# A change to a kernel

A Trainium2 kernel in raw Bass. Each change is traced through the code before it is run; then its result is given, and at the end why.

## The inputs

From the reference program:

~~~python
kernel_name = 'mk_seq_preln_d1_jaxref_r8_5f08cf'
~~~

The reference program's inputs, by name, type and shape:

~~~text
L0_attn_x: float32 [4, 1024, 128]
L0_attn_W_in: float32 [8, 16, 64]
L0_attn_conv_w: float32 [8, 32, 4]
L0_attn_conv_b: float32 [8, 32]
L0_attn_W_xp: float32 [8, 32, 33]
L0_attn_W_dt: float32 [8, 1, 32]
L0_attn_b_dt: float32 [8, 32]
L0_attn_A_log: float32 [8, 32, 16]
L0_attn_Dp: float32 [8, 32]
L0_attn_W_out: float32 [8, 32, 16]
L0_ffn_Wr: float32 [128, 8]
L0_ffn_br: float32 [8]
L0_ffn_W1: float32 [8, 128, 256]
L0_ffn_b1: float32 [8, 256]
L0_ffn_W2: float32 [8, 256, 128]
L0_ffn_b2: float32 [8, 128]
~~~

## The kernel

This version passes the check below. Parts that the changes do not touch are left out, as marked.

~~~python
from contextlib import ExitStack
import concourse.bass as bass
from concourse import mybir
F32 = mybir.dt.float32
BF16 = mybir.dt.bfloat16
ALU = mybir.AluOpType
ACT = mybir.ActivationFunctionType
AX_X = mybir.AxisListType.X
P = 128
H = 8
DH = P // H
NT, NS, NQ = 2, 4, 4
DI = NT * NS * NQ
DT = NS * NQ
N = 16
E = 8
HID = 256
TOK = 512
SEQ = 1024
TT = TOK // P
TAPS = 4
# ... lines 22 to 30 stand in the diff
K_ORD = K_HM2 + H
K_END = K_ORD + TT * E
C_CW, C_CB = 0, NT * TAPS
C_XP = C_CB + NT
C_BDT = C_XP + NT * XP
# ... lines 36 to 41 stand in the diff
    n_chunks = x.shape[0] // TOK
    n_pairs = n_chunks // 2
    ctx = ExitStack()
    with ctx:
        def sb(name, shape, dt=F32):
            return ctx.enter_context(nc.sbuf_tensor(name, shape, dt))
        def sem(name):
            return ctx.enter_context(nc.semaphore(name))
# ... lines 50 to 58 left out
        w1 = sb("w1", [P, E, HID])
        b1 = sb("b1", [P, E * 2])
        w2 = sb("w2", [P, E, 2, P])
        b2 = sb("b2", [E, P])
# ... lines 63 to 68 left out
        minus_half = sb("minus_half", [P, TT])
# ... lines 70 to 78 left out
        xc = sb("xc", [P, 2, NT, TOK])
# ... lines 80 to 82 left out
        val = sb("val", [P, 2, NT, TOK])
        pieces = sb("pieces", [P, 3, 2, NT, TOK], BF16)
# ... lines 85 to 90 left out
        yg = sb("yg", [P, NT, TOK])
        xres = sb("xres", [P, TT, P])
        x2 = sb("x2", [P, TT, P])
        st6c = sb("st6c", [P, TT, 6])
        mvc = sb("mvc", [P, TT, 2])
        varc = sb("varc", [P, TT])
        rstdc = sb("rstdc", [P, TT])
        xn2 = sb("xn2", [P, TT, P])
        xn2T = sb("xn2T", [P, TOK])
        lg = sb("lg", [P, TT, E])
# ... lines 101 to 105 left out
        both = sb("both", [P, TT, E])
        shifted = sb("shifted", [P, TT, E])
        expo = sb("expo", [P, TT, E])
        masked = sb("masked", [P, TT, E])
        total = sb("total", [P, TT])
        inv = sb("inv", [P, TT])
        gates = sb("gates", [P, TT, E])
        gT = sb("gT", [E, TOK])
        hid = sb("hid", [P, 2, 2, TOK])
        acc = sb("acc", [P, TT, P])
        ps_dt = [ctx.enter_context(nc.psum_tensor(f"ps_dt{i}", [P, TOK], F32)) for i in range(2)]
        ps_dx = [ctx.enter_context(nc.psum_tensor(f"ps_dx{i}", [P, TOK], F32)) for i in range(2)]
        ps_y = ctx.enter_context(nc.psum_tensor("ps_y", [P, TOK], F32))
        ps_a = ctx.enter_context(nc.psum_tensor("ps_a", [P, TOK], F32))
        ps_c = [ctx.enter_context(nc.psum_tensor(f"ps_c{i}", [P, TOK], F32)) for i in range(2)]
        ident = cst[:, K_ID:K_ID + P]
# ... lines 122 to 124 left out
        order = cst[:, K_ORD:K_ORD + TT * E].rearrange("p (t e) -> p t e", t=TT)
# ... lines 126 to 143 left out
        s_bc = sem("bc_ready")
        s_spa = sem("softplus_act")
        s_dt = sem("dt_ready")
        s_dx = sem("dtx_ready")
        s_pc = sem("pieces_act")
        s_re = sem("pieces_pool")
        s_sk = sem("stack_loaded")
# ... lines 151 to 163 left out
        s_st2 = sem("c_stats")
        s_rs2 = sem("c_rstd")
        s_xn2 = sem("c_normalized")
        s_t2 = sem("xn2_transposed")
        s_x2T = sem("xn2T_ready")
        s_lo = sem("router_full")
        s_rt = sem("routing_steps")
        s_ex = sem("router_exp")
# ... lines 172 to 178 stand in the diff
        s_ad = sem("expert_added")
        s_ao = sem("acc_parts")
        s_out = sem("out_stored")
        R_STEPS = 18
# ... lines 183 to 188 stand in the diff
            step(1, 0, None, 1)
            with eng.Fori(0, n_pairs - 1) as k:
                step(2 * k + 2, 2 * k + 1, 2 * k, 0)
                step(2 * k + 3, 2 * k + 2, 2 * k + 1, 1)
            step(None, n_chunks - 1, n_chunks - 2, 0)
            step(None, None, n_chunks - 1, 1)
        def nonneg(eng, s, value):
            if isinstance(value, int) and value <= 0:
                return
            eng.wait_ge(s, value)
        @block.sync
        def _(sp):
            sp.dma_start(cst[:, :], consts).then_inc(s_w1, 16)
            sp.dma_start(chn[:, :], chan).then_inc(s_w1, 16)
            sp.dma_start(win_c[:, :], w_in).then_inc(s_w1, 16)
            sp.dma_start(wdt_b[:, :], w_dt.partition_broadcast(P)).then_inc(s_w1, 16)
            sp.dma_start(alog[:, :], a_log).then_inc(s_w1, 16)
            sp.dma_start(w1[:, :, :], w_1.rearrange("e d h -> d e h")).then_inc(s_w2, 16)
            sp.dma_start(w2[:, :, :, :], w_2.rearrange("e (k h) d -> h e k d", h=P)).then_inc(s_w2, 16)
            sp.dma_start(wr[:, :], w_r).then_inc(s_w2, 16)
            sp.dma_start(br[:, :], b_r).then_inc(s_w2, 16)
            sp.dma_start(b1[:, :], b_1).then_inc(s_w2, 16)
            sp.dma_start(b2[:, :], b_2).then_inc(s_w2, 16)
            def load(dst, c, done):
                rows = x[bass.ds(c * TOK, TOK), :].rearrange("(t p) c -> p t c", p=P)
                sp.dma_start(dst[:, :, :], rows).then_inc(done, 16)
            def step(ca, cb, cc, par):
                if ca is not None:
# ... lines 217 to 225 stand in the diff
                if cc is not None:
                    sp.wait_ge(s_ad, 1 + E * (cc + 1))
                    rows = out[bass.ds(cc * TOK, TOK), :].rearrange("(t p) c -> p t c", p=P)
                    sp.dma_start(rows, acc[:, :, :]).then_inc(s_out, 16)
                    sp.wait_ge(s_out, 16 * (cc + 1))
                    if not (isinstance(cc, int) and cc == n_chunks - 1):
                        load(xres, cc + 1, s_xr)
                elif cb is not None:
# ... lines 234 to 236 left out
        def _(pool):
            def product(c, i, par):
                n = DI * c + i
                pool.wait_ge(s_h, n + 1)
                if i % NS == 0:
                    nonneg(pool, s_y, NR * c + i // NS - 1)
                if i == 0:
                    pool.wait_ge(s_bc, 2 * c + 2)
                pool.tensor_tensor(prod[:, n_mod(i), :], state[:, n_mod(i), :], bc[:, par, 1, :],
                                   ALU.mult).then_inc(s_pr, 1)
# ... lines 247 to 253 stand in the diff
                            g = i // NS
# ... lines 255 to 290 stand in the diff
                pool.tensor_tensor(yg[:, T, :], yg[:, T, :], sz[:, par, T, :], ALU.mult).then_inc(s_yg, 1)
            pool.wait_ge(s_sel, 1)
            steps(pool, step)
        @block.scalar
        def _(act):
            act.wait_ge(s_w1, 16 * SMALL)
            act.preload_act_table_set("natural_log_exp_and_others")
            act.activation(pos_a[:, :], alog[:, :], ACT.Exp).then_inc(s_apos, 1)
            def decays(c, i):
                n = DI * c + i
                T, q, s = channel(i)
                d = DT * T + NQ * s + q
                act.wait_ge(s_bdt, n + 1)
                nonneg(act, s_h, n - RING + 1)
                act.activation(decay[:, n_mod(i), :], ps_dt[i % 2][:, :], ACT.Exp,
                               scale=neg_a[:, d:d + 1]).then_inc(s_de, 1)
            def a_copy(dst, job, c, done):
                act.wait_ge(s_ta, 9 * c + job + 1)
                act.activation(dst, ps_a[:, :], ACT.Copy).then_inc(done, 1)
# ... lines 310 to 316 stand in the diff
                nonneg(act, s_dt, 2 * c + T)
                act.activation(soft[:, :], val[:, 0, T, :], ACT.Abs).then_inc(s_spa, 1)
                act.wait_ge(s_spa, 8 * c + 4 * T + 2)
                act.activation(soft[:, :], soft[:, :], ACT.Exp, scale=-1.0).then_inc(s_spa, 1)
                act.wait_ge(s_spa, 8 * c + 4 * T + 3)
                act.activation(soft[:, :], soft[:, :], ACT.Ln, bias=1.0).then_inc(s_spa, 1)
            def relu(c, e, half):
# ... lines 324 to 330 stand in the diff
                    nonneg(act, s_xn, TT * ca)
# ... lines 332 to 352 stand in the diff
                                    nonneg(act, s_yg, 2 * (ca - 1))
                                act.activation(sz[:, par, T, :], ps_a[:, :], ACT.Silu).then_inc(s_sz, 1)
# ... lines 355 to 398 stand in the diff
        def _(pe):
            pe.wait_ge(s_w1, 16 * SMALL)
            pe.wait_ge(s_sel, 1)
            pe.wait_ge(s_wmix, 1)
            def bcast(c, i, w, par):
                n = DI * c + i
                T, q, s = channel(i)
                if w == 0:
                    nonneg(pe, s_de, n - 1)
                    bank, done = ps_dt[i % 2], s_bdt
                else:
                    nonneg(pe, s_dr, n - 1)
                    bank, done = ps_dx[i % 2], s_bdx
                pe.matmul(bank[:, :], sel[:, q, :], stack[:, par, s, w, T, :],
                          start=True, stop=True).then_inc(done, 1)
            def y_group(c, g):
                q = g % NQ
                pe.wait_ge(s_pr, DI * c + NS * g + NS)
                if q == 0:
                    nonneg(pe, s_ys, 2 * c + g // NQ)
                for s in range(NS):
                    mm = pe.matmul(ps_y[32 * s:32 * s + 32, :], ysel[:, q, :], prod[:, n_mod(NS * g + s), :],
                                   start=(q == 0), stop=(q == NQ - 1))
                mm.then_inc(s_y, 1)
            def project(weights, rhs):
                for j, (a, b) in enumerate(zip(weights, rhs)):
# ... lines 425 to 552 stand in the diff
            wout2 = wout[:, :, :, :].rearrange("p t h i -> p t (h i)")
            steps(pe, step)
        @block.vector
        def _(dve):
            dve.wait_ge(s_w1, 16 * SMALL)
            dve.memset(ones[:, :], 1.0)
            dve.memset(minus_half[:, :], -0.5)
# ... lines 560 to 563 left out
            for T in range(NT):
# ... lines 565 to 568 left out
                for T2 in range(NT):
                    dve.scalar_tensor_tensor(
# ... lines 571 to 573 left out
                        op0=ALU.mult, op1=ALU.mult)
                last = dve.tensor_tensor(
                    wout[:, T, :, :],
                    chn[:, C_WO + T * DH:C_WO + (T + 1) * DH].unsqueeze(1).to_broadcast([P, H, DH]),
                    head_of_ch.unsqueeze(2).to_broadcast([P, H, DH]), ALU.mult)
            last.then_inc(s_wmix, 1)
            dve.wait_ge(s_apos, 1)
# ... lines 581 to 586 stand in the diff
                nonneg(dve, s_h, n - 3)
                dve.tensor_tensor(drive[:, i % 4, :], ps_dx[i % 2][:, :], bc[:, par, 0, :],
                                  ALU.mult).then_inc(s_dr, 1)
            def scan(c, i, par):
                n = DI * c + i
                dve.wait_ge(s_de, n + 1)
                dve.wait_ge(s_dr, n + 1)
                if i % NS == 0 and (i >= RING) == (par == 0):
# ... lines 595 to 602 left out
                dve.tensor_tensor_scan(state[:, n_mod(i), :], decay[:, n_mod(i), :], drive[:, i % 4, :],
                                       initial, ALU.mult, ALU.add).then_inc(s_h, 1)
            def carries(c, i):
                return half(c, NR) + i // NS + 1
            def half(c, per):
# ... lines 608 to 610 left out
            def stats(src, st, m, v, done, c, k):
# ... lines 612 to 617 left out
                if k == 2:
                    dve.wait_ge(done, 9 * c + 2 * TT)
                    dve.tensor_scalar(v[:, :], m[:, :, 1], EPS, None, ALU.add).then_inc(done, 1)
            def normalize(src, m, r, dst, done):
                for t in range(TT):
                    dve.tensor_scalar(dst[:, t, :], src[:, t, :], m[:, t, 0:1], r[:, t:t + 1],
                                      ALU.subtract, ALU.mult).then_inc(done, 1)
            def conv(c, k):
                for T in range(NT):
                    taps = chn[:, C_CW + TAPS * T + k:C_CW + TAPS * T + k + 1]
                    src = xin[:, T, k:k + TOK]
                    if k == 0:
                        dve.wait_ge(s_xin, 2 * c + T + 1)
                        if T == 0:
                            nonneg(dve, s_xc, 2 * c)
                        dve.tensor_scalar(cv[:, T, :], src, taps, chn[:, C_CB + T:C_CB + T + 1],
                                          ALU.mult, ALU.add).then_inc(s_cv, 1)
                    else:
                        dve.wait_ge(s_cv, 8 * c + 2 * k + T - 1)
                        dve.scalar_tensor_tensor(out=cv[:, T, :], in0=src, scalar=taps, in1=cv[:, T, :],
                                                 op0=ALU.mult, op1=ALU.add).then_inc(s_cv, 1)
            def softplus(c, T):
                dve.wait_ge(s_spa, 8 * c + 4 * T + 4)
                dve.scalar_tensor_tensor(out=val[:, 0, T, :], in0=val[:, 0, T, :], scalar=0.0, in1=soft[:, :],
                                         op0=ALU.max, op1=ALU.add).then_inc(s_dt, 1)
            def skip(c, T, par):
# ... lines 644 to 646 left out
                dve.scalar_tensor_tensor(out=yg[:, T, :], in0=xc[:, par, T, :],
                                         scalar=chn[:, C_DP + T:C_DP + T + 1], in1=ps_y[:, :],
                                         op0=ALU.mult, op1=ALU.add).then_inc(s_ys, 1)
            def over_e(ap):
                return ap.unsqueeze(2).to_broadcast([P, TT, E])
            def routing(c, k):
                base = R_STEPS * c
                if k > 0:
# ... lines 655 to 661 stand in the diff
                    op = dve.tensor_tensor(eq[:, 0, :, :], lg[:, :, :], over_e(top[:, 0, :]), ALU.is_equal)
                elif k == 3:
                    op = dve.tensor_tensor(eq[:, 0, :, :], eq[:, 0, :, :], order, ALU.mult)
                elif k == 4:
                    op = dve.tensor_reduce(first[:, 0, :], eq[:, 0, :, :], AX_X, ALU.max)
                elif k == 5:
                    op = dve.tensor_tensor(pick[:, 0, :, :], eq[:, 0, :, :], over_e(first[:, 0, :]), ALU.is_equal)
                elif k == 6:
                    op = dve.scalar_tensor_tensor(out=lg2[:, :, :], in0=pick[:, 0, :, :], scalar=-BIG,
                                                  in1=lg[:, :, :], op0=ALU.mult, op1=ALU.add)
                elif k == 7:
                    op = dve.tensor_reduce(top[:, 1, :], lg2[:, :, :], AX_X, ALU.max)
                elif k == 8:
                    op = dve.tensor_tensor(eq[:, 1, :, :], lg2[:, :, :], over_e(top[:, 1, :]), ALU.is_equal)
                elif k == 9:
                    op = dve.tensor_tensor(eq[:, 1, :, :], eq[:, 1, :, :], order, ALU.mult)
                elif k == 10:
                    op = dve.tensor_reduce(first[:, 1, :], eq[:, 1, :, :], AX_X, ALU.max)
                elif k == 11:
                    op = dve.tensor_tensor(shifted[:, :, :], lg[:, :, :], over_e(top[:, 0, :]), ALU.subtract)
                elif k == 12:
                    op = dve.tensor_tensor(pick[:, 1, :, :], eq[:, 1, :, :], over_e(first[:, 1, :]), ALU.is_equal)
                elif k == 13:
                    op = dve.tensor_tensor(both[:, :, :], pick[:, 0, :, :], pick[:, 1, :, :], ALU.add)
                elif k == 14:
                    dve.wait_ge(s_ex, c + 1)
                    op = dve.tensor_tensor(masked[:, :, :], expo[:, :, :], both[:, :, :], ALU.mult)
                elif k == 15:
                    op = dve.tensor_reduce(total[:, :], masked[:, :, :], AX_X, ALU.add)
                elif k == 16:
                    op = dve.reciprocal(inv[:, :], total[:, :])
                elif k == 17:
                    op = dve.tensor_tensor(gates[:, :, :], masked[:, :, :], over_e(inv[:, :]), ALU.mult)
# ... lines 695 to 775 stand in the diff
                                drives(cb, i + 1, bpar)
                            if k == 1:
# ... lines 778 to 783 stand in the diff
                            fill_a(ca, i, k, par)
# ... lines 785 to 795 stand in the diff
    import numpy as np
    import concourse.bacc as bacc
    from concourse.bass_utils import run_bass_kernel_spmd
# ... lines 799 to 837 left out
~~~

## The check

Each version is built for the chip and then run in the instruction-level simulator with its race detector on. The run must end, and the outputs must be finite and agree with the reference within bounds. A version can fail by a data race, a semaphore race, a deadlock, NaN or inf, wrong values, a read of memory that it has not written, or a refusal by the build. The simulator fills memory that was never written with NaN and refuses most reads of bytes that still belong to an earlier tile.

## Change 1, to the kernel above

~~~diff
--- before.py
+++ after.py
@@ -22,9 +22,15 @@
 EPS = 1e-5
 XP = 1 + 2 * N
 RING = 8
-SHIFT = 2
 LOOK = 3
 BIG = 3.0e38
+A_STAT, A_NORM, A_TURN, A_IN, A_CONV, A_SILU = 2, 4, 5, 6, 8, 12
+A_BC, A_DT, A_SPLIT = 13, 15, 17
+C_SKIP, C_OUT, C_NORM, C_TURN, C_ROUTE, C_GATES, C_BIAS = 2, 4, 6, 7, 9, 20, 22
+Y_AT = 6
+EXPERTS_AT = 10
+UNIT, LEVEL, Y_TIME = 0.85, 1.75, 0.9
+TAKEN = {A_SILU: 2.0, A_BC: 1.7, A_BC + 1: 1.7, A_DT: 1.7, A_DT + 2: 1.7}
 K_ID, K_SEL, K_YSEL = 0, 128, 128 + NQ * P
 K_HM1 = K_YSEL + NQ * 32
 K_HM2 = K_HM1 + H
@@ -36,6 +42,20 @@
 C_DP = C_BDT + NT
 C_WO = C_DP + NT
 C_END = C_WO + NT * DH
+def expert_slots():
+    order = [("hidden", 0, 0), ("hidden", 0, 1)]
+    for e in range(E):
+        order += [("hidden", e + 1, 0)] * (e + 1 < E) + [("out", e, 0)]
+        order += [("hidden", e + 1, 1)] * (e + 1 < E) + [("out", e, 1)]
+    slots = {i: [] for i in range(DI)}
+    room, n = 0.0, 0
+    for i in range(EXPERTS_AT, DI):
+        room += LEVEL - TAKEN.get(i, 0.0) - (Y_TIME if i % NS == Y_AT % NS else 0.0)
+        while n < len(order) and (room >= UNIT or i == DI - 1):
+            slots[i].append(order[n])
+            room -= UNIT
+            n += 1
+    return slots
 def channel(i):
     return i // DT, i % DT // NS, i % NS
 def build(nc, x, consts, chan, w_in, w_dt, a_log, w_r, b_r, w_1, b_1, w_2, b_2, out):
@@ -172,7 +192,7 @@
         s_gt = sem("gates_transposed")
         s_gT = sem("gT_ready")
         s_b2 = sem("b2_full")
-        s_ai = sem("acc_started")
+        s_ai = sem("b2_added")
         s_l1 = sem("hidden_full")
         s_re1 = sem("relu_ready")
         s_l2 = sem("expert_full")
@@ -183,6 +203,7 @@
         SMALL = 5
         FFN = 6
         NR = DI // NS
+        units = expert_slots()
         block = ctx.enter_context(nc.Block())
         def steps(eng, step):
             step(0, None, None, 0)
@@ -217,9 +238,9 @@
                     nonneg(sp, s_bdx, DI * (ca - 1))
                     for piece in range(3):
                         if piece < 2:
-                            sp.wait_ge(s_pc, 4 * ca + 2 * piece + 2)
+                            sp.wait_ge(s_pc, 8 * ca + 6 + 2 * piece)
                         else:
-                            sp.wait_ge(s_re, 4 * ca + 4)
+                            sp.wait_ge(s_re, 8 * ca + 8)
                         for s in range(NS):
                             sp.dma_start(stack[32 * piece:32 * piece + 32, par, s, :, :, :],
                                          pieces[32 * s:32 * s + 32, piece, :, :, :]).then_inc(s_sk, 16)
@@ -247,7 +268,6 @@
             def step(ca, cb, cc, par):
                 bpar = 1 - par
                 for i in range(DI):
-                    j = i - SHIFT
                     if cb is not None:
                         product(cb, i, bpar)
                         if bpar == 0 and i % NS == NS - 1:
@@ -255,36 +275,37 @@
                             r = n_mod(i - NS + 1)
                             pool.tensor_copy(carry[:, NS * g:NS * g + NS],
                                              state[:, r:r + NS, TOK - 1]).then_inc(s_ca, 1)
-                        if i == 20:
+                        if i == 28:
                             gate(cb, 0, bpar)
+                    if cc is not None:
+                        if i == C_SKIP:
+                            gate(cc, 1, par)
+                        if i == C_NORM:
+                            pool.wait_ge(s_st2, 9 * cc + 9)
+                            pool.tensor_tensor(rstdc[:, :], varc[:, :], minus_half[:, :], ALU.pow).then_inc(s_rs2, 1)
                     if ca is not None:
-                        if j == 1:
+                        if i == A_STAT + 1:
                             pool.wait_ge(s_st, 9 * ca + 9)
                             pool.tensor_tensor(rstd[:, :], var[:, :], minus_half[:, :], ALU.pow).then_inc(s_rs, 1)
-                        if j == 17:
-                            pool.wait_ge(s_dt, 2 * ca + 2)
-                            nonneg(pool, s_re, 4 * ca)
-                            pool.tensor_tensor(val[:, 1, :, :], val[:, 0, :, :], xc[:, par, :, :],
-                                               ALU.mult).then_inc(s_dx, 1)
-                        if j in (18, 19):
-                            w = j - 18
-                            if w == 0:
-                                pool.wait_ge(s_dx, ca + 1)
-                            pool.wait_ge(s_pc, 4 * ca + w + 1)
-                            pool.tensor_tensor(val[:, w, :, :], val[:, w, :, :], pieces[:, 0, w, :, :],
-                                               ALU.subtract).then_inc(s_re, 1)
-                        if j in (21, 22):
-                            w = j - 21
-                            pool.wait_ge(s_re, 4 * ca + w + 1)
-                            pool.wait_ge(s_pc, 4 * ca + 2 + w + 1)
-                            pool.tensor_tensor(pieces[:, 2, w, :, :], val[:, w, :, :], pieces[:, 1, w, :, :],
-                                               ALU.subtract).then_inc(s_re, 1)
-                    if cc is not None:
-                        if i == 2:
-                            gate(cc, 1, par)
-                        if i == 6:
-                            pool.wait_ge(s_st2, 9 * cc + 9)
-                            pool.tensor_tensor(rstdc[:, :], varc[:, :], minus_half[:, :], ALU.pow).then_inc(s_rs2, 1)
+                        for T in range(NT):
+                            k = i - A_SPLIT - 5 * T
+                            if k == 0:
+                                pool.wait_ge(s_dt, 2 * ca + T + 1)
+                                pool.tensor_tensor(val[:, 1, T, :], val[:, 0, T, :], xc[:, par, T, :],
+                                                   ALU.mult).then_inc(s_dx, 1)
+                            if k in (1, 2):
+                                w = k - 1
+                                if w == 0:
+                                    pool.wait_ge(s_dx, 2 * ca + T + 1)
+                                pool.wait_ge(s_pc, 8 * ca + 4 * T + w + 1)
+                                pool.tensor_tensor(val[:, w, T, :], val[:, w, T, :], pieces[:, 0, w, T, :],
+                                                   ALU.subtract).then_inc(s_re, 1)
+                            if k in (3, 4):
+                                w = k - 3
+                                pool.wait_ge(s_re, 8 * ca + 4 * T + w + 1)
+                                pool.wait_ge(s_pc, 8 * ca + 4 * T + 2 + w + 1)
+                                pool.tensor_tensor(pieces[:, 2, w, T, :], val[:, w, T, :], pieces[:, 1, w, T, :],
+                                                   ALU.subtract).then_inc(s_re, 1)
             def gate(c, T, par):
                 pool.wait_ge(s_ys, 2 * c + T + 1)
                 pool.wait_ge(s_sz, 2 * c + 2)
@@ -310,7 +331,7 @@
             def softplus(c, T):
                 act.wait_ge(s_ta, 9 * c + 7 + T + 1)
                 if T == 0:
-                    nonneg(act, s_re, 4 * c)
+                    nonneg(act, s_re, 8 * c)
                 act.activation(val[:, 0, T, :], ps_a[:, :], ACT.Identity,
                                bias=chn[:, C_BDT + T:C_BDT + T + 1]).then_inc(s_spa, 1)
                 act.wait_ge(s_spa, 8 * c + 4 * T + 1)
@@ -324,7 +345,7 @@
                 act.wait_ge(s_l1, 2 * E * c + 2 * e + half + 1)
                 if e >= 2:
                     act.wait_ge(s_l2, E * c + e - 1)
-                act.activation(hid[:, e % 2, half, :], ps_c[l1_bank(e, half)][:, :], ACT.Relu,
+                act.activation(hid[:, e % 2, half, :], ps_c[0][:, :], ACT.Relu,
                                bias=b1[:, 2 * e + half:2 * e + half + 1]).then_inc(s_re1, 1)
             def step(ca, cb, cc, par):
                 if ca is not None:
@@ -332,21 +353,32 @@
                     rows = x[bass.ds(ca * TOK, TOK), :].rearrange("(t p) c -> p t c", p=P)
                     act.dma_start(xt[:, :, :], rows).then_inc(s_x, 16)
                 for i in range(DI):
-                    j = i - SHIFT
-                    if cb is not None:
-                        if i == 0:
-                            decays(cb, 0)
-                        if i + 1 < DI:
-                            decays(cb, i + 1)
+                    if cb is not None and i + 1 < DI:
+                        decays(cb, i + 1)
+                    if ca is not None and i == DI - 1:
+                        decays(ca, 0)
+                    if cc is not None:
+                        if i == C_TURN:
+                            act.wait_ge(s_t2, cc + 1)
+                            act.activation(xn2T[:, :], ps_c[0][:, :], ACT.Copy).then_inc(s_x2T, 1)
+                        if i == C_ROUTE + 4:
+                            act.wait_ge(s_rt, R_STEPS * cc + 12)
+                            act.activation(expo[:, :, :], shifted[:, :, :], ACT.Exp).then_inc(s_ex, 1)
+                        if i == C_GATES:
+                            act.wait_ge(s_gt, cc + 1)
+                            act.activation(gT[:, :], ps_a[0:E, :], ACT.Copy).then_inc(s_gT, 1)
+                        for kind, e, half in units[i]:
+                            if kind == "hidden":
+                                relu(cc, e, half)
                     if ca is not None:
-                        if j == 3:
+                        if i == A_TURN:
                             a_copy(xnT[:, :], 0, ca, s_xnT)
-                        if j == 4:
+                        if i == A_IN:
                             act.wait_ge(s_pad, ca + 1)
                             a_copy(xin[:, 0, TAPS - 1:], 1, ca, s_xin)
-                        if j == 5:
+                        if i == A_IN + 1:
                             a_copy(xin[:, 1, TAPS - 1:], 2, ca, s_xin)
-                        if j == 8:
+                        if i == A_SILU:
                             for T in range(NT):
                                 act.wait_ge(s_ta, 9 * ca + 3 + T + 1)
                                 if T == 0:
@@ -355,44 +387,28 @@
                                 act.wait_ge(s_cv, 8 * ca + 7 + T)
                                 act.activation(xc[:, par, T, :], cv[:, T, :], ACT.Silu).then_inc(s_xc, 1)
                             act.preload_act_table_set("natural_log_exp_and_others")
-                        if j == 10:
+                        if i == A_BC:
                             nonneg(act, s_pr, DI * (ca - 1))
                             a_copy(bc[:, par, 0, :], 5, ca, s_bc)
-                        if j == 11:
+                        if i == A_BC + 1:
                             a_copy(bc[:, par, 1, :], 6, ca, s_bc)
-                        if j == 13:
-                            softplus(ca, 0)
-                        if j == 15:
-                            softplus(ca, 1)
-                        if j in (16, 18):
-                            w = (j - 16) // 2
-                            nonneg(act, s_sk, 16 * 12 * ca)
-                            if w == 0:
-                                act.wait_ge(s_dt, 2 * ca + 2)
-                            else:
-                                act.wait_ge(s_dx, ca + 1)
-                            act.activation(pieces[:, 0, w, :, :], val[:, w, :, :], ACT.Copy).then_inc(s_pc, 1)
-                        if j in (19, 20):
-                            w = j - 19
-                            act.wait_ge(s_re, 4 * ca + w + 1)
-                            act.activation(pieces[:, 1, w, :, :], val[:, w, :, :], ACT.Copy).then_inc(s_pc, 1)
-                    if cc is not None:
-                        if i == 8:
-                            act.wait_ge(s_t2, cc + 1)
-                            act.activation(xn2T[:, :], ps_c[1][:, :], ACT.Copy).then_inc(s_x2T, 1)
-                        if i == 9:
-                            relu(cc, 0, 0)
-                        if i == 10:
-                            relu(cc, 0, 1)
-                        if i == 13:
-                            act.wait_ge(s_rt, R_STEPS * cc + 12)
-                            act.activation(expo[:, :, :], shifted[:, :, :], ACT.Exp).then_inc(s_ex, 1)
-                        if i == 15:
-                            act.wait_ge(s_gt, cc + 1)
-                            act.activation(gT[:, :], ps_c[1][0:E, :], ACT.Copy).then_inc(s_gT, 1)
-                        if 17 <= i < 31:
-                            e = 1 + (i - 17) // 2
-                            relu(cc, e, (i - 17) % 2)
+                        if i in (A_DT, A_DT + 2):
+                            softplus(ca, (i - A_DT) // 2)
+                        for T in range(NT):
+                            k = i - A_SPLIT - 5 * T
+                            if k in (0, 1):
+                                w = k
+                                if (w, T) == (0, 0):
+                                    nonneg(act, s_sk, 16 * 12 * ca)
+                                if w == 0:
+                                    act.wait_ge(s_dt, 2 * ca + T + 1)
+                                else:
+                                    act.wait_ge(s_dx, 2 * ca + T + 1)
+                                act.activation(pieces[:, 0, w, T, :], val[:, w, T, :], ACT.Copy).then_inc(s_pc, 1)
+                            if k in (2, 3):
+                                w = k - 2
+                                act.wait_ge(s_re, 8 * ca + 4 * T + w + 1)
+                                act.activation(pieces[:, 1, w, T, :], val[:, w, T, :], ACT.Copy).then_inc(s_pc, 1)
             act.wait_ge(s_aneg, 1)
             steps(act, step)
         @block.tensor
@@ -425,128 +441,121 @@
                     mm = pe.matmul(ps_a[:, :], a, b, start=(j == 0), stop=(j == len(weights) - 1))
                 mm.then_inc(s_ta, 1)
             def stage_a(c, i, par):
-                j = i - SHIFT
                 xcs = [xc[:, par, T, :] for T in range(NT)]
-                if j == 3:
+                if i == A_TURN:
                     nonneg(pe, s_spa, 8 * c)
+                    nonneg(pe, s_ai, c - 1)
                     pe.wait_ge(s_xn, TT * (c + 1))
                     for t in range(TT):
                         mm = pe.transpose(ps_a[:, t * P:(t + 1) * P], xn[:, t, :], ident)
                     mm.then_inc(s_ta, 1)
-                if j == 4:
+                if i == A_IN:
                     pe.wait_ge(s_xnT, c + 1)
                     project([win2[:, 0, :]], [xnT[:, :]])
-                if j == 5:
+                if i == A_IN + 1:
                     pe.wait_ge(s_xin, 2 * c + 1)
                     project([win2[:, 1, :]], [xnT[:, :]])
-                if j == 6:
+                if i == A_IN + 2:
                     pe.wait_ge(s_xin, 2 * c + 2)
                     project([win2[:, 2, :]], [xnT[:, :]])
-                if j == 8:
+                if i == A_SILU:
                     pe.wait_ge(s_sz, 2 * c + 1)
                     project([win2[:, 3, :]], [xnT[:, :]])
-                if j == 10:
+                if i == A_BC:
                     pe.wait_ge(s_sz, 2 * c + 2)
                     pe.wait_ge(s_xc, 2 * c + 2)
                     project([wbc2[:, 0, T, :] for T in range(NT)], xcs)
-                if j == 11:
+                if i == A_BC + 1:
                     pe.wait_ge(s_bc, 2 * c + 1)
                     project([wbc2[:, 1, T, :] for T in range(NT)], xcs)
-                if j == 12:
+                if i == A_DT:
                     pe.wait_ge(s_bc, 2 * c + 2)
                     project([wdt2[:, T, 0, :] for T in range(NT)], xcs)
-                if j == 14:
+                if i == A_DT + 2:
                     pe.wait_ge(s_spa, 8 * c + 1)
                     project([wdt2[:, T, 1, :] for T in range(NT)], xcs)
             def hidden(c, e, half):
-                bank = ps_c[l1_bank(e, half)]
-                pe.matmul(bank[:, :], w1[:, e, half * P:(half + 1) * P], xn2T[:, :],
+                if (e, half) != (0, 0):
+                    pe.wait_ge(s_re1, 2 * E * c + 2 * e + half)
+                pe.matmul(ps_c[0][:, :], w1[:, e, half * P:(half + 1) * P], xn2T[:, :],
                           start=True, stop=True).then_inc(s_l1, 1)
-            def expert_out(c, e):
-                pe.wait_ge(s_re1, 2 * E * c + 2 * e + 2)
-                bank = ps_c[l2_bank(e)]
-                for t in range(TT):
+            def expert_out(c, e, part):
+                if part == 0:
+                    pe.wait_ge(s_re1, 2 * E * c + 2 * e + 2)
+                    if e == 0:
+                        pe.wait_ge(s_rt, R_STEPS * c + 1)
+                    else:
+                        pe.wait_ge(s_ad, 1 + E * c + e)
+                for t in range(2 * part, 2 * part + 2):
                     for half in range(2):
-                        mm = pe.matmul(bank[:, t * P:(t + 1) * P], hid[:, e % 2, half, t * P:(t + 1) * P],
+                        mm = pe.matmul(ps_c[1][:, t * P:(t + 1) * P], hid[:, e % 2, half, t * P:(t + 1) * P],
                                        w2[:, e, half, :], start=(half == 0), stop=(half == 1))
-                mm.then_inc(s_l2, 1)
+                if part == 1:
+                    mm.then_inc(s_l2, 1)
             def stage_c(c, i):
-                if i == 1:
+                if i == C_SKIP - 1:
                     y_group(c, NR - 1)
-                if i == 4:
+                if i == C_OUT:
                     pe.wait_ge(s_yg, 2 * c + 2)
                     pe.wait_ge(s_ad, 1 + E * c)
                     for t in range(TT):
                         for T in range(NT):
-                            mm = pe.matmul(ps_c[0][:, t * P:(t + 1) * P], yg[:, T, t * P:(t + 1) * P],
+                            mm = pe.matmul(ps_c[1][:, t * P:(t + 1) * P], yg[:, T, t * P:(t + 1) * P],
                                            wout2[:, T, :], start=(T == 0), stop=(T == NT - 1))
                     mm.then_inc(s_op, 1)
-                if i == 7:
+                if i == C_TURN:
                     pe.wait_ge(s_xn2, TT * (c + 1))
                     for t in range(TT):
-                        mm = pe.transpose(ps_c[1][:, t * P:(t + 1) * P], xn2[:, t, :], ident)
+                        mm = pe.transpose(ps_c[0][:, t * P:(t + 1) * P], xn2[:, t, :], ident)
                     mm.then_inc(s_t2, 1)
-                if i == 8:
+                if i == C_ROUTE:
                     pe.wait_ge(s_x2T, c + 1)
                     pe.wait_ge(s_x2, c + 1)
                     if isinstance(c, int):
                         pe.wait_ge(s_w2, 16 * FFN)
                     for t in range(TT):
-                        cols = ps_c[0][:, t * E:(t + 1) * E]
+                        cols = ps_c[1][:, t * E:(t + 1) * E]
                         pe.matmul(cols, xn2T[:, t * P:(t + 1) * P], wr[:, :], start=True, stop=False)
                         mm = pe.matmul(cols, ones[:, :], br[:, :], start=False, stop=True)
                     mm.then_inc(s_lo, 1)
-                    hidden(c, 0, 0)
-                if i == 9:
-                    pe.wait_ge(s_rt, R_STEPS * c + 1)
-                    hidden(c, 0, 1)
-                if i == 14:
+                if i == C_GATES:
                     pe.wait_ge(s_rt, R_STEPS * (c + 1))
-                    pe.wait_ge(s_re1, 2 * E * c + 1)
+                    pe.wait_ge(s_spa, a_done(c, 8, 5))
                     for t in range(TT):
-                        mm = pe.matmul(ps_c[1][0:E, t * P:(t + 1) * P], gates[:, t, :], ident, start=True, stop=True)
+                        mm = pe.matmul(ps_a[0:E, t * P:(t + 1) * P], gates[:, t, :], ident, start=True, stop=True)
                     mm.then_inc(s_gt, 1)
-                if i == 15:
+                if i == C_BIAS:
                     pe.wait_ge(s_gT, c + 1)
-                    pe.wait_ge(s_re1, 2 * E * c + 2)
                     for t in range(TT):
-                        mm = pe.matmul(ps_c[0][:, t * P:(t + 1) * P], gT[:, t * P:(t + 1) * P], b2[:, :],
+                        mm = pe.matmul(ps_a[:, t * P:(t + 1) * P], gT[:, t * P:(t + 1) * P], b2[:, :],
                                        start=True, stop=True)
                     mm.then_inc(s_b2, 1)
-                if 16 <= i < 30:
-                    e = (i - 16) // 2
-                    if i % 2 == 0:
-                        if e >= 1:
-                            pe.wait_ge(s_ad, 1 + E * c + e)
-                        hidden(c, e + 1, 0)
-                        if e == 0:
-                            pe.wait_ge(s_ai, c + 1)
-                        expert_out(c, e)
-                    else:
-                        pe.wait_ge(s_re1, 2 * E * c + 2 * (e + 1) + 1)
-                        hidden(c, e + 1, 1)
-                if i == 31:
-                    pe.wait_ge(s_ad, 1 + E * c + E - 1)
-                    expert_out(c, E - 1)
+                for kind, e, half in units[i]:
+                    (hidden if kind == "hidden" else expert_out)(c, e, half)
+            def a_done(c, per, at):
+                if isinstance(c, int) and c + 2 >= n_chunks:
+                    return per * n_chunks
+                return per * (c + 2) + at
             def step(ca, cb, cc, par):
                 bpar = 1 - par
-                if cb is not None:
-                    pe.wait_ge(s_sk, 16 * 12 * (cb + 1))
-                    for i in range(LOOK):
-                        bcast(cb, i, 0, bpar)
-                    bcast(cb, 0, 1, bpar)
                 for i in range(DI):
                     if cb is not None:
                         if i + LOOK < DI:
                             bcast(cb, i + LOOK, 0, bpar)
                         if i + 1 < DI:
                             bcast(cb, i + 1, 1, bpar)
-                        if i >= 6 and (i - 6) % NS == 0:
-                            y_group(cb, (i - 6) // NS)
+                        if i >= Y_AT and (i - Y_AT) % NS == 0:
+                            y_group(cb, (i - Y_AT) // NS)
+                    if ca is not None and i + LOOK >= DI:
+                        if i + LOOK == DI:
+                            pe.wait_ge(s_sk, 16 * 12 * (ca + 1))
+                        bcast(ca, i + LOOK - DI, 0, par)
+                        if i == DI - 1:
+                            bcast(ca, 0, 1, par)
+                    if cc is not None:
+                        stage_c(cc, i)
                     if ca is not None:
                         stage_a(ca, i, par)
-                    if cc is not None:
-                        stage_c(cc, i)
             win2 = win[:, :, :].rearrange("p (m e) h -> p m (e h)", m=4)
             wbc2 = wbc[:, :, :, :, :].rearrange("p b t h n -> p b t (h n)")
             wdt2 = wdt[:, :, :, :, :].rearrange("p k t d h -> p k t (d h)")
@@ -581,6 +590,7 @@
             dve.tensor_scalar(neg_a[:, :], pos_a[:, :], -1.0, None, ALU.mult).then_inc(s_aneg, 1)
             dve.wait_ge(s_aneg, 1)
             dve.memset(both[:, :, :], 0.0).then_inc(s_ad, 1)
+            dve.memset(inv[:, :], 0.0).then_inc(s_ai, 1)
             def drives(c, i, par):
                 n = DI * c + i
                 dve.wait_ge(s_bdx, n + 1)
@@ -655,7 +665,7 @@
                     dve.wait_ge(s_rt, base + k)
                 if k == 0:
                     dve.wait_ge(s_lo, c + 1)
-                    op = dve.tensor_copy(lg[:, :, :], ps_c[0][:, 0:TT * E].rearrange("p (t e) -> p t e", t=TT))
+                    op = dve.tensor_copy(lg[:, :, :], ps_c[1][:, 0:TT * E].rearrange("p (t e) -> p t e", t=TT))
                 elif k == 1:
                     op = dve.tensor_reduce(top[:, 0, :], lg[:, :, :], AX_X, ALU.max)
                 elif k == 2:
@@ -695,81 +705,85 @@
                 op.then_inc(s_rt, 1)
             def add_expert(c, e):
                 dve.wait_ge(s_l2, E * c + e + 1)
-                if e > 0:
+                if e == 0:
+                    dve.wait_ge(s_rt, R_STEPS * (c + 1))
+                    before = x2
+                else:
                     dve.wait_ge(s_ad, 1 + E * c + e)
-                else:
-                    dve.wait_ge(s_ai, c + 1)
-                bank = ps_c[l2_bank(e)]
+                    before = acc
+                if e == last_out(C_BIAS - 1) + 1:
+                    dve.wait_ge(s_ai, c + 2)
                 for t in range(TT):
-                    op = dve.scalar_tensor_tensor(out=acc[:, t, :], in0=bank[:, t * P:(t + 1) * P],
-                                                  scalar=gates[:, t, e:e + 1], in1=acc[:, t, :],
+                    op = dve.scalar_tensor_tensor(out=acc[:, t, :], in0=ps_c[1][:, t * P:(t + 1) * P],
+                                                  scalar=gates[:, t, e:e + 1], in1=before[:, t, :],
                                                   op0=ALU.mult, op1=ALU.add)
                 op.then_inc(s_ad, 1)
+            def add_bias(c, e):
+                dve.wait_ge(s_b2, c + 1)
+                dve.wait_ge(s_ad, 1 + E * c + e + 1)
+                dve.tensor_tensor(acc[:, :, :], ps_a[:, :].rearrange("p (t d) -> p t d", t=TT),
+                                  acc[:, :, :], ALU.add).then_inc(s_ai, 1)
+            def last_out(i):
+                return max(e for j in range(i + 1) for kind, e, half in units[j] if (kind, half) == ("out", 1))
             def fill_a(c, i, k, par):
-                j = i - SHIFT
-                if j == 0 and k == 0:
+                if i == A_STAT and k == 0:
                     dve.wait_ge(s_x, 16 * (c + 1))
                     stats(xt, st6, mv, var, s_st, c, 0)
-                if j == 0 and k == 1:
+                if i == A_STAT and k == 1:
                     stats(xt, st6, mv, var, s_st, c, 1)
-                if j == 1 and k == 0:
+                if i == A_STAT + 1 and k == 0:
                     stats(xt, st6, mv, var, s_st, c, 2)
-                if j == 2 and k == 1:
+                if i == A_NORM and k == 1:
                     dve.wait_ge(s_rs, c + 1)
                     nonneg(dve, s_ta, 9 * (c - 1) + 1)
                     normalize(xt, mv, rstd, xn, s_xn)
-                if j == 3 and k == 0:
+                if i == A_TURN and k == 0:
                     nonneg(dve, s_cv, 8 * c)
                     if par == 0:
                         dve.memset(xin[:, :, 0:TAPS - 1], 0.0).then_inc(s_pad, 1)
                     else:
                         dve.tensor_copy(xin[:, :, 0:TAPS - 1], xin[:, :, TOK:TOK + TAPS - 1]).then_inc(s_pad, 1)
-                if j in (6, 7):
-                    if j == 6 and k == 0:
+                if A_CONV <= i < A_CONV + TAPS and k == 1:
+                    if i == A_CONV:
                         dve.wait_ge(s_pad, c + 1)
-                    conv(c, 2 * (j - 6) + k)
-                if j in (14, 16) and k == 1:
-                    softplus(c, (j - 14) // 2)
+                    conv(c, i - A_CONV)
+                if i in (A_DT + 1, A_DT + 3) and k == 1:
+                    softplus(c, (i - A_DT - 1) // 2)
             def fill_c(c, i, k, par):
-                if i == 2 and k == 0:
+                if i == C_SKIP and k == 0:
                     skip(c, 1, par)
-                if i == 5:
+                if i == C_OUT + 1:
                     if k == 0:
                         dve.wait_ge(s_op, c + 1)
                         dve.wait_ge(s_xr, 16 * (c + 1))
-                        dve.tensor_tensor(x2[:, :, :], ps_c[0][:, :].rearrange("p (t d) -> p t d", t=TT),
+                        dve.tensor_tensor(x2[:, :, :], ps_c[1][:, :].rearrange("p (t d) -> p t d", t=TT),
                                           xres[:, :, :], ALU.add).then_inc(s_x2, 1)
                     else:
                         dve.wait_ge(s_x2, c + 1)
                         stats(x2, st6c, mvc, varc, s_st2, c, 0)
-                if i == 6:
+                if i == C_NORM:
                     stats(x2, st6c, mvc, varc, s_st2, c, 1 + k)
-                if i == 7 and k == 0:
+                if i == C_NORM + 1 and k == 0:
                     dve.wait_ge(s_rs2, c + 1)
                     normalize(x2, mvc, rstdc, xn2, s_xn2)
-                if 9 <= i < 9 + R_STEPS // 4:
-                    routing(c, 4 * (i - 9) + 2 * k)
-                    routing(c, 4 * (i - 9) + 2 * k + 1)
-                if i == 13:
+                if C_ROUTE <= i < C_ROUTE + R_STEPS // 4:
+                    routing(c, 4 * (i - C_ROUTE) + 2 * k)
+                    routing(c, 4 * (i - C_ROUTE) + 2 * k + 1)
+                if i == C_ROUTE + 4:
                     routing(c, 16 + k)
-                if i == 16 and k == 0:
-                    dve.wait_ge(s_b2, c + 1)
-                    dve.tensor_tensor(acc[:, :, :], ps_c[0][:, :].rearrange("p (t d) -> p t d", t=TT),
-                                      x2[:, :, :], ALU.add).then_inc(s_ai, 1)
-                if 17 <= i < 31 and i % 2 == 1 and k == 1:
-                    add_expert(c, (i - 17) // 2)
-                if i == 31 and k == 1:
-                    add_expert(c, E - 1)
+                if i == C_BIAS and k == 1:
+                    add_bias(c, last_out(C_BIAS - 1))
+                if k == 1:
+                    for kind, e, half in units[i]:
+                        if (kind, half) == ("out", 1):
+                            add_expert(c, e)
             def step(ca, cb, cc, par):
                 bpar = 1 - par
-                if cb is not None:
-                    dve.wait_ge(s_bc, 2 * cb + 1)
-                    drives(cb, 0, bpar)
                 for i in range(DI):
                     for k in range(2):
-                        if ca is not None and (i, k) == (SHIFT, 1):
+                        if ca is not None and (i, k) == (A_STAT, 1):
                             dve.wait_ge(s_st, 9 * ca + TT)
-                        if cc is not None and (i, k) == (6, 0):
+                        if cc is not None and (i, k) == (C_NORM, 0):
                             dve.wait_ge(s_st2, 9 * cc + TT)
                         if cb is not None:
                             if k == 0 and i + 1 < DI:
@@ -778,6 +792,9 @@
                                 scan(cb, i, bpar)
                                 if i == 19:
                                     skip(cb, 0, bpar)
+                        if ca is not None and (i, k) == (DI - 1, 0):
+                            dve.wait_ge(s_bc, 2 * ca + 1)
+                            drives(ca, 0, par)
                         if cc is not None:
                             fill_c(cc, i, k, par)
                         if ca is not None:
@@ -785,11 +802,6 @@
             steps(dve, step)
 def n_mod(i):
     return i % RING
-def l1_bank(e, half):
-    job = (3, 4)[half] if e == 0 else (3 * e + 4, 3 * e + 6)[half]
-    return job % 2
-def l2_bank(e):
-    return (3 * e + 8 if e < E - 1 else 28) % 2
 def kernel(L0_attn_x, L0_attn_W_in, L0_attn_conv_w, L0_attn_conv_b, L0_attn_W_xp, L0_attn_W_dt,
            L0_attn_b_dt, L0_attn_A_log, L0_attn_Dp, L0_attn_W_out, L0_ffn_Wr, L0_ffn_br, L0_ffn_W1,
            L0_ffn_b1, L0_ffn_W2, L0_ffn_b2):
~~~

### Trace

1. The diff in order.
- Constants: `SHIFT` goes; slot constants and `TAKEN` come.
- `expert_slots()` makes a static list of hidden/out units.
- `s_ai` is renamed and `units` is built.
- SP: new thresholds on `s_pc` and `s_re`.
- Pool: gates move to 28 and 2; the `val`/`pieces` split runs per T.
- ACT: relu reads only `ps_c[0]`, gT is read from `ps_a`, and `decays(ca,0)` moves to i=31.
- PE: `ps_a` also takes gates and bias; experts use `ps_c[0]` and `ps_c[1]`; the first bcasts move into the previous step's tail.
- DVE: `add_expert(0)` starts from `x2`, `add_bias` is new, conv is spread out, `drives(ca,0)` moves.
- `l1_bank` and `l2_bank` are removed.

2. Slots by hand. i=10 has room 1.75-0.9=0.85, giving h(0,0). i=11: h(0,1), h(1,0). Slots 12 to 16 are empty (room falls to about -1.0, then 0.8). Slot 17 sits at about 0.85, so out(0,0) lands at 17, or at 18 if rounding falls short. Then 18 h(1,1); 19 out(0,1), h(2,0); 20 out(1,0), h(2,1); 21 out(1,1), h(3,0); 22 out(2,0); 23 h(3,1), out(2,1); …; 30 out(5,1); 31 the last six. All 32 units are placed, and either rounding gives `last_out(21)` = 1. One list serves all engines.

3. `ps_c[0]`. The transposes at PE i=7 overwrite the last relu's bank; PE already met `s_re1` 2E(c-1)+16 in `expert_out(7,0)`. `hidden(0,0)` comes after `pe.wait_ge(s_x2T, c + 1)` at i=9. Each later hidden has `pe.wait_ge(s_re1, 2 * E * c + 2 * e + half)`, exactly the preceding relu's count. No second writer reaches an unread bank.

4. `ps_c[1]`. Out projection at i=4 waits `s_ad` 1+E*c, so the last add has read. The router waits `s_x2`; `expert_out(0)` waits `s_rt` R*c+1, the copy to `lg`; e>0 waits `s_ad` 1+E*c+e. Part 1 carries no wait, but `add_expert` starts only on `s_l2`, raised at part 1. Does a `start` in part 1 harm part 0? The Trainium skill says `first_mm` clears bits, not data, and each t pair is closed before the next starts. Sums stay.

5. `ps_a`. For chunk ca, jobs run at i=5,6,7,8,12,13,14,15,17, a total of nine. Can gates at i=20 overwrite unread data? `pe.wait_ge(s_spa, a_done(c, 8, 5))` gives 8(c+2)+5 with c+2 = ca: the T=1 Identity, the last `ps_a` reader. In the two closing steps it is 8*n_chunks, which was reached. The bias at 22 waits `s_gT`; `add_bias` waits `s_b2`. The next transpose waits `s_ai` >= ca-1; the memset gives 1, and `add_bias(ca-3)` gives ca-1. For ca=2 that is 1, for ca=3 it is 2. In the final step gates have no such transpose before them, but `s_rt` R*(c+1) follows DVE's own `s_ai` wait in the prior chunk's `add_expert(2)`. Every pair is ordered.

6. `acc`. `add_expert(0)` writes it with `before = x2`; might the previous chunk's store still be reading it? SP issues `load(xres, cc + 1, s_xr)` only after the `s_out` wait, and DVE met `s_xr` 16*(c+1) at i=5. Gates are covered by `s_rt` R*(c+1). `add_bias(c,1)` waits `s_ad` for e=1; e=2 waits `s_ai` c+2. The store waits `s_ad` 1+E*(cc+1), downstream of all of them. `add_bias` has one PSUM input, which is legal. The bias is added exactly once.

7. The `inv` memset raises `s_ai`; could it collide with the reciprocal? PE takes `s_ai` >= 1 at i=5 of step (2,1,0), then `s_lo` at i=9, which DVE awaits before routing. That chain orders them.

8. Pool/ACT split. ACT `s_pc` counts: T=0 at 17..20 gives 1..4, T=1 at 22..25 gives 5..8. Pool `s_re`: 18..21 gives 1..4, 23..26 gives 5..8. Pool subtract w waits 8ca+4T+w+1; ACT's second piece waits the same `s_re` index; the last Pool piece waits `s_pc` +3, +4. SP piece 0 needs 8ca+6 (T=1, w=1 first piece), piece 1 needs 8ca+8, piece 2 `s_re` 8ca+8. Is `val[:,0,T]` changed before Pool's product has read it? `s_dx` 2ca+T+1 precedes the subtract. Overwrite of `val` waits `s_re` 8c, and of `pieces` `s_sk` 192*ca. All counts agree.

9. Tail bcasts. PE i=29 waits `s_sk` 192*(ca+1); SP needs ACT 25 and Pool 26, neither of which needs PE 29. bcast(ca,0) needs `s_de` 32ca-1, i.e. `decays(cb,30)` at ACT 29; bcast(ca,1) needs `decays(cb,31)` at ACT 30; bcast(ca,2) needs 32ca+1, `decays(ca,0)`, which stands before the relus at ACT 31. That one waits `s_bdt` from PE 29 and `s_h` 32ca-7, so scan 24 has released decay slot 0. `drives(ca,0)` at DVE (31,0) waits `s_bdx` from PE 31, issued before `stage_c`, and `s_h` 32ca-3, freeing drive slot 0. Step 0 has negative thresholds that `nonneg` skips.

10. Cycles elsewhere. DVE (12,1) routing 14 needs ACT 13 `expo`; ACT 12 silu needs conv 3 at DVE (11,1) and PE 12, whose waits are earlier work. ACT 19 needs Pool 18, which needs scan 18 and thus `decays(18)` at ACT 17. PE 20 needs ACT 17; PE 22 needs ACT 20; DVE (22,1) needs PE 22. PE 31 `out(7,0)` needs `add_expert(6)`, which needs `out(6,1)` just ahead. `relu(2,0)` needs `s_l2` from `out(0,1)`, which precedes h(2,0) in slot 19. None closes a cycle.

11. Other moves. Conv at 8..11 keeps the `s_cv` chain, and `xin` is overwritten only after `s_pad`, which follows `s_cv` 8c. `gate(cb,0)` at Pool 28 still precedes the out projection, which waits `s_yg` 2c+2. `xc` and `sz` of this parity are guarded by `s_yg` 2*(ca-1), reached at Pool 2. The DVE helper `half(c, per)` is shadowed only inside `fill_c` and the generator, neither of which calls it. The carry lines inside `scan` and the `s_op` wait in `skip` are left out and unchanged.

12. Weighing: no fault was found. The riskiest new access is the gates matmul into shared `ps_a`, closed by `a_done` together with the `s_ai` wait at `A_TURN`; next is the PE tail waiting on `s_sk`. The forecast is a pass, with residual risk in the long wait graph.

Verdict before the run: it passes the check (chance of passing: 85 in 100).

### Result

The version passed the check.

## Why change 1 passed

A near version failed with a data race:

~~~text
PsumBankConflict: PSUM bank conflict (core 0): DVE READ(ps_c0) and the earlier PE WRITE(ps_c0) both use PSUM bank 6, partitions 0-31, and nothing orders them: the earlier instruction is PE instruction #190 and engine DVE is only synchronized with PE instructions through #183.
Prior Instruction I-2488 :  PE Matmult out=[dt.float32@ps_c0_set:[[512, 128], [1, 512]]] in=[dt.float32@xn2T_set:[[512, 128], [1, 512]], dt.float32@w1_set:[[2048, 128], [1, 128]]] start_tensor_calc=True stop_tensor_calc=True tile_size=(128, 128) tile_position=(0, 0)  update:S[hidden_full]++1
[cut]
~~~

From that version to this one:

~~~diff
--- before.py
+++ after.py
@@ -666,5 +666,5 @@
                 if k == 0:
                     dve.wait_ge(s_lo, c + 1)
-                    op = dve.tensor_copy(lg[:, :, :], ps_c[0][:, 0:TT * E].rearrange("p (t e) -> p t e", t=TT))
+                    op = dve.tensor_copy(lg[:, :, :], ps_c[1][:, 0:TT * E].rearrange("p (t e) -> p t e", t=TT))
                 elif k == 1:
                     op = dve.tensor_reduce(top[:, 0, :], lg[:, :, :], AX_X, ALU.max)
~~~

The easy place to break was the router's bank. After the change, PE writes the logits with `cols = ps_c[1][:, t * E:(t + 1) * E]` and raises `s_lo`, while the hidden layers write `ps_c[0][:, :]`. `routing` k=0 waits `s_lo` and must copy from the same bank: `op = dve.tensor_copy(lg[:, :, :], ps_c[1][:, 0:TT * E]...`. The next writer of that bank, `expert_out` with e == 0 and part 0, waits `s_rt` R_STEPS * c + 1, which is this copy.

The near version differs only in copying from `ps_c[0]`. `s_lo` covers PE up to the router's last matmul, likely instruction #183. PE then issues a hidden matmul without waiting for the copy. The message names that write: `w1` times `xn2T` into ps_c0, `hidden_full` raised, #190, likely `hidden(0, 0)`. DVE is synchronised only through #183, so nothing orders the read against it.

The rule comes from the message and the Trainium skill's PSUM page: two engines on one bank and quadrant need an order. By the code, that copy would also have taken values other than the logits as `lg` (not run past the message).

On a chip. No chip run of this version is shown, and a pass in the simulator leaves that open.

The trace in hindsight. The forecast was right. Step 4 decided it: router, the copy counted as `s_rt` R*c+1, then `expert_out`; the `s_lo` wait between router and copy is named only in step 7. Step 4 never quoted the copy's source operand, `ps_c[1]`, the very line the near version gets wrong; step 3 covered the writers of `ps_c[0]`.

Step 9 has one phrase that is too broad: "Step 0 has negative thresholds that `nonneg` skips". For the three w == 0 tail bcasts of chunk 0 the `s_de` thresholds are -1, 0 and 1; the last is a real wait, met by `decays(ca, 0)`, which ACT issues before its relus at i=31.

Step 1 says that the gates move to 28 and 2; only `gate(cb, 0)` changes slot, from 20 to 28, while `gate(cc, 1)` ran at i == 2 before the change as well.

The other counts recompute, including 32 units, nine `ps_a` jobs and 8(c+2)+5. The pass settles in the simulator the long wait graph, with whichever rounding slot 17 took; it does not show which.

To carry over. When a change reassigns PSUM banks, pair every reader's bank operand with the writer whose semaphore it waits on, then check that the bank's next writer waits for that reader.
